# A change to a kernel

A Trainium2 kernel in raw Bass. Each change is traced through the code before it is run; then its result is given, and at the end why.

## The kernel

This version passes the check below. Parts that the changes do not touch are left out, as marked.

~~~python
from contextlib import ExitStack
import concourse.bass as bass
from concourse import mybir
F32 = mybir.dt.float32
BF16 = mybir.dt.bfloat16
ACT = mybir.ActivationFunctionType
ALU = mybir.AluOpType
AX = mybir.AxisListType
P = 128
D = 256
KIN = D // P
H, HD = 16, 16
HPG = 4
HG = H // HPG
CH = 512
TPC = CH // P
HID = 1024
HT = HID // P
NGATE, NSH = 15, 2
TOPK = 3
LN_EPS, RMS_EPS = 1e-5, 1e-6
LEAD = 3
Q_PART = (0, 0, 1, 0, 2, 1)
K_PART = (0, 1, 0, 2, 0, 1)
NPROD = len(Q_PART)
ROWS = NPROD * HD
AUG = ROWS + 3
VSLOTS = 4
E_BANK, O_BANK, M_BANK = 0, 4, 5
M_BANKS = 3
class Steps:
    def __init__(self, sem, per_batch):
        self.sem, self.per_batch, self.n = sem, per_batch, 0
    def did(self, ins):
        ins.then_inc(self.sem, 1)
        self.n += 1
        return self.n
    def wait(self, eng, b, n=None):
        eng.wait_ge(self.sem, b * self.per_batch + (self.n if n is None else n))
def build(nc, io, B, S, totals):
    C = S // CH
    KT = S // P
    U = KT
    NC = HG * C
    assert S % CH == 0 and U > LEAD and NC > 2
    RING_PRO = 4 * (U + LEAD) + 1
    RING_BODY = 4 * U + 1
    RING_STAGE = RING_PRO + (NC - 1) * RING_BODY
    MT_PRO, MT_BODY = 4 * U + 6, 4 * (U - LEAD) + 6
    counts = {}
    with ExitStack() as ctx:
        def sb(name, shape, dt=F32):
            return ctx.enter_context(nc.sbuf_tensor(name, shape, dt))
        def sem(name):
            return ctx.enter_context(nc.semaphore(name))
        ident = sb("ident", [P, P])
        ident_bf = sb("ident_bf", [P, P], BF16)
        wq, wk, wv = (sb(n, [P, KIN, D]) for n in ("wq", "wk", "wv"))
        NOUT = D + NGATE + NSH
        wprs = sb("wprs", [P, KIN, NOUT])
        ak, av, ar, ao = (sb(n, [P, KIN, D]) for n in ("ak", "av", "ar", "ao"))
        wfc = sb("wfc", [P, KIN, HID])
        wmlp = sb("wmlp", [P, HT, D])
        bq, bv, bp = (sb(n, [P, D]) for n in ("bq", "bv", "bp"))
        embs = sb("embs", [P, D])
        brs = sb("brs", [P, NGATE + NSH])
        bk = sb("bk", [P, KIN])
        temp = sb("temp", [P, 4, H])
        mixs, mlps = sb("mixs", [P, D]), sb("mlps", [P, D])
        decay = sb("decay", [P, 2, KIN])
        x_res = sb("x_res", [P, KT, D])
        bn = sb("bn", [P, KT, 6])
        mv = sb("mv", [P, KT, 2])
        rstd = sb("rstd", [P, KT])
        msq = sb("msq", [P, 2, KT])
        k6 = sb("k6", [P, 2 * HPG * S], BF16)
        v_ring = sb("v_ring", [P, VSLOTS, HPG, 2 * HD])
        pmax = sb("pmax", [P, HPG * TPC * C])
        negm = sb("negm", [P, 2, HPG * TPC])
        mparts = sb("mparts", [P, 3 * HPG * TPC], BF16)
        mrow = sb("mrow", [3 * HPG, CH], BF16)
        rden = sb("rden", [P, KT, H])
        rnorm = sb("rnorm", [P, 2, TPC * H])
        newton = sb("newton", [P, TPC * H])
        NG = NGATE + NSH
        lg = sb("lg", [P, KT, NG])
        gsm = sb("gsm", [P, 8, KT])
        sw = sb("sw", [P, KT, NSH])
        top = sb("top", [P, KT, 8])
        R = HT * CH
        work = sb("work", [P, 6 * R])
        assert KT * D <= R and HPG * S <= 2 * R
        def region(first, words=KT * D):
            return work[:, first * R:first * R + words]
        q6 = region(0, HPG * S).bitcast(BF16)
        o_t = region(2, HG * S)
        prob = region(4, 2 * HPG * CH).rearrange("p (s h q) -> p s h q", s=2, h=HPG)
        v_all = region(5).rearrange("p (t d) -> p t d", d=D)
        xn_t = region(2).rearrange("p (k t) -> p k t", k=KIN)
        xn = region(4).rearrange("p (t d) -> p t d", d=D)
        tmp = region(0, 2 * R)
        kf = tmp[:, 0:1024].rearrange("p (a t) -> p a t", a=2)
        kst = tmp[:, 1024:2560].bitcast(BF16).rearrange("p (a r t) -> p a r t", a=2, r=3)
        qn = tmp[:, 2560:3584].rearrange("p (a t) -> p a t", a=2)
        qsq = tmp[:, 3584:4608].rearrange("p (a t) -> p a t", a=2)
        qf = tmp[:, 4608:5632].rearrange("p (a t) -> p a t", a=2)
        qst = tmp[:, 5632:7168].bitcast(BF16).rearrange("p (a r t) -> p a r t", a=2, r=3)
        hn = region(0).rearrange("p (t d) -> p t d", d=D)
        h_t = region(1).rearrange("p (k t) -> p k t", k=KIN)
        y = region(4).rearrange("p (t d) -> p t d", d=D)
        n1 = region(0).rearrange("p (t d) -> p t d", d=D)
        n1_t = region(2).rearrange("p (k t) -> p k t", k=KIN)
        rw = region(3).rearrange("p (k t) -> p k t", k=KIN)
        rt = region(4).rearrange("p (k t) -> p k t", k=KIN)
        x1 = region(5).rearrange("p (t d) -> p t d", d=D)
        ksb = sb("ksb", [P, 2, CH])
        st = sb("st", [P, 2, KIN, CH + 1])
        hid = region(3, 2 * R).rearrange("p (a h t) -> p a h t", a=2, h=HT)
        z_relu = ksb
        ps = ctx.enter_context(nc.psum_tensor("ps", [P, 8, CH], F32))
        k_scr = nc.dram_tensor("k_scr", [3, D, S], BF16, kind="Internal").ap()
        q_scr = nc.dram_tensor("q_scr", [3, D, S], BF16, kind="Internal").ap()
        consts_in = sem("consts_in")
        setup_step = sem("setup_step")
        setup_done = sem("setup_done")
        pool_setup = sem("pool_setup")
# ... lines 127 to 142 left out
        v_slot, pv_done, o_copied = sem("v_slot"), sem("pv_done"), sem("o_copied")
        max_ready, max_free, m_step = sem("max_ready"), sem("max_free"), sem("m_step")
        mrow_ready, mrow_in = sem("mrow_ready"), sem("mrow_in")
        on_ps, hn_ready, ht_ps, ht_sb, y_ps, y_read = (
            sem(n) for n in ("on_ps", "hn_ready", "ht_ps", "ht_sb", "y_ps", "y_read"))
# ... lines 148 to 159 left out
        NCONST = 24
        def waited(eng):
            eng.nop(nofuse=True)
        @block.sync
        def _(sp):
            def tiles(w, n):
                return w.rearrange("(k p) n -> p k n", k=n)
# ... lines 167 to 186 left out
            def load_operands(s, hg):
                half = (hg % 2) * HPG * S
                for r in range(NPROD):
                    for op, scr, part in ((k6, k_scr, K_PART[r]), (q6, q_scr, Q_PART[r])):
                        sp.dma_start(
                            op[HD * r:HD * r + HD, half:half + HPG * S].rearrange("d (h t) -> d h t", h=HPG),
                            scr[part, hg * HPG * HD:(hg + 1) * HPG * HD, :].rearrange("(h d) t -> d h t", h=HPG),
                        ).then_inc(ops_loaded, 16)
            def ffn(s):
# ... lines 196 to 209 left out
                def load_mrow(ch):
                    sp.wait_ge(mrow_ready, s * NC + ch + 1)
                    rows = q6[ROWS:AUG, :].rearrange("r (g t) -> r g t", t=S)
                    sp.dma_start(rows[:, bass.ds(((ch // C) % 2) * HPG, HPG), bass.ds((ch % C) * CH, CH)],
                                 mrow[:, :]).then_inc(mrow_in, 16)
                load_mrow(0)
                for hg in range(HG):
                    with sp.Fori(0, C if hg < HG - 1 else C - 1) as c:
                        load_mrow(hg * C + c + 1)
                    if hg + 2 < HG:
                        sp.wait_ge(qk_ready, 2 * U * (s * NC + (hg + 1) * C))
                        sp.wait_ge(ops_loaded, 32 * NPROD * (s * HG + hg + 2))
                        load_operands(s, hg + 2)
# ... lines 223 to 238 left out
        def _(gp):
# ... lines 240 to 244 left out
            def ffn(b, s):
                for c in range(C):
                    for a in range(KIN):
                        gp.wait_ge(k_read, s * KIN * C + KIN * c + a + 1)
                        pool.did(gp.tensor_tensor(kf[:, a, :], kf[:, a, :], kst[:, a, 0, :], ALU.subtract))
                        pool.wait(gp, b)
                        waited(gp)
                        pool.did(gp.tensor_copy(kst[:, a, 1, :], kf[:, a, :]))
                        pool.wait(gp, b)
                        gp.tensor_tensor(kst[:, a, 2, :], kf[:, a, :], kst[:, a, 1, :], ALU.subtract)\
                          .then_inc(k_parts, 1)
                gp.wait_ge(xn_ready, (s + 1) * C)
# ... lines 257 to 260 left out
                def v_slots(ch, g0):
                    group = gp.snap((ch // C) * (HPG * HD)) if not isinstance(ch, int) else (ch // C) * HPG * HD
                    for u in range(U):
                        gp.wait_ge(pv_done, g0 + u + 1)
                        waited(gp)
                        gp.tensor_copy(v_ring[:, u % VSLOTS, :, 0:HD],
                                       v_all[:, u, bass.ds(group, HPG * HD)]
                                       .rearrange("p (h d) -> p h d", h=HPG)).then_inc(v_slot, 1)
                with gp.Fori(0, NC) as i:
                    v_slots(i, (s * NC + i) * U)
            with gp.Fori(0, B) as b:
                pool.n = 0
# ... lines 273 to 282 left out
        def _(act):
# ... lines 284 to 292 left out
            def guess(b, dst, src):
                act_steps.did(act.activation(dst, src, ACT.Ln))
                act_steps.wait(act, b)
                return act.activation(dst, dst, ACT.Exp, scale=-0.5)
            def transposed(b_c, ps_sem, sb_sem, dst, c):
                for kt in range(KIN):
                    act.wait_ge(ps_sem, b_c * KIN + kt + 1)
                    act.copy(dst[:, kt, c * CH:(c + 1) * CH], ps[:, kt, :]).then_inc(sb_sem, 1)
            def ffn(b, s):
                def parts(c, bank, kind_ps, n0, f, stage, stored, bias, done):
                    for a in range(KIN):
                        act.wait_ge(kind_ps, n0 + a + 1)
                        if c >= 1:
                            act.wait_ge(stored[a], (s * C + c) * 16)
                        act.activation(f[:, a, :], ps[:, bank + a, :], ACT.Identity,
                                       bias=bias[:, a:a + 1] if bias is not None else 0.0)
                        act.activation(stage[:, a, 0, :], ps[:, bank + a, :], ACT.Identity,
                                       bias=bias[:, a:a + 1] if bias is not None else 0.0).then_inc(done, 1)
                act.wait_ge(var_ready, s + 1)
                guess(b, rstd[:, :], mv[:, :, 1]).then_inc(rstd_ready, 1)
                transposed(s * C, xt_ps, xt_sb, xn_t, 0)
                for c in range(C):
# ... lines 315 to 319 left out
                    guess(b, rnorm[:, 1, :], rnorm[:, 0, :]).then_inc(q_rn, 1)
                    parts(c, 4, k_ps, n0, kf, kst, k_stored, bk, k_read)
                    if c + 1 < C:
                        transposed(s * C + c + 1, xt_ps, xt_sb, xn_t, c + 1)
                    parts(c, 0, qt_ps, n0, qf, qst, q_stored, None, qt_read)
                def exp_unit(n, u):
                    for half in range(2):
                        act.wait_ge(qk_ready, 2 * (n * U + u) + half + 1)
                        if half == 0:
                            act.wait_ge(pv_done, n * U + u - 1 + VSLOTS)
                        act.activation(prob[:, u % 2, 2 * half:2 * half + 2, :],
                                       ps[:, E_BANK + 2 * half:E_BANK + 2 * half + 2, :], ACT.Exp)\
                           .then_inc(exp_done, 1)
                def copy_out(i):
                    act.wait_ge(pv_done, (s * NC + i) * U + U + VSLOTS)
                    act.copy(o_t[:, bass.ds(i * CH, CH)], ps[:, O_BANK, :]).then_inc(o_copied, 1)
                exp_unit(s * NC, 0)
                with act.Fori(0, NC - 1) as i:
                    for u in range(1, U):
                        exp_unit(s * NC + i, u)
                    exp_unit(s * NC + i + 1, 0)
                    copy_out(i)
                for u in range(1, U):
                    exp_unit(s * NC + NC - 1, u)
                copy_out(NC - 1)
                for t in range(KT):
                    if t % 2 == 0:
# ... lines 347 to 350 left out
                        if p == 0:
                            continue
                    for tt in ((t - 2, t - 1) if t % 2 == 0 else ()):
                        read_y(s, tt)
                for tt in (KT - 2, KT - 1):
# ... lines 356 to 358 left out
            def read_y(s, t):
                act.wait_ge(y_ps, s * KT + t + 1)
                act.copy(y[:, t, :], ps[:, 4 + t % 4, 0:D])
                act.copy(lg[:, t, :], ps[:, 4 + t % 4, D:NOUT]).then_inc(y_read, 1)
            with act.Fori(0, B) as b:
# ... lines 364 to 374 left out
                for c in range(C):
                    for kt in range(KIN):
                        n = b * KIN * C + KIN * c + kt
                        act.wait_ge(kvr_ps, 2 * n + 1)
                        if c >= 1:
                            act.wait_ge(kv_read, n - KIN + 1)
                        elif True:
                            act.wait_ge(kv_read, b * KIN * C)
                        act.copy(ksb[:, kt, :], ps[:, 2 + kt, :]).then_inc(k_copied, 1)
# ... lines 384 to 395 left out
                def square(n):
                    c, j = divmod(n, HT)
                    act.wait_ge(fc_read, b * HT * C + n + 1)
                    if c >= 2:
                        act.wait_ge(out_ps, b * 2 * C + 2 * (c - 1))
                    act.activation(hid[:, c % 2, j, :], z_relu[:, j % 2, :], ACT.Square, scale=0.5)\
                       .then_inc(hid_ready, 1)
# ... lines 403 to 417 left out
        def _(ve):
# ... lines 419 to 422 left out
            ve.wait_ge(setup_step, 1)
            ve.tensor_tensor(temp[:, 2, :], temp[:, 1, :], temp[:, 3, :], ALU.max).then_inc(setup_step, 1)
            ve.tensor_tensor(ao[:, :, :], ao[:, :, :], mixs[:, :].unsqueeze(1).broadcast_to([P, KIN, D]), ALU.mult)
            ve.tensor_tensor(wmlp[:, :, :], wmlp[:, :, :], mlps[:, :].unsqueeze(1).broadcast_to([P, HT, D]), ALU.mult)
# ... lines 427 to 429 left out
            ve.wait_ge(setup_step, 7)
            ve.scalar_tensor_tensor(temp[:, 0, :], temp[:, 1, :], 0.0, temp[:, 2, :], ALU.max, ALU.add)\
              .then_inc(setup_step, 1)
            ve.wait_ge(setup_step, 8)
            ve.tensor_scalar(temp[:, 0, :], temp[:, 0, :], HD ** -0.5, None, ALU.mult).then_inc(setup_step, 1)
            ve.wait_ge(setup_step, 9)
            ve.tensor_tensor(embs[:, :].rearrange("p (h d) -> p h d", h=H), embs[:, :].rearrange("p (h d) -> p h d", h=H),
                             temp[:, 0, :].unsqueeze(2).broadcast_to([P, H, HD]), ALU.mult).then_inc(setup_step, 1)
            ve.wait_ge(setup_step, 10)
            ve.memset(st[:, :, :, 0:1], 0.0).then_inc(setup_done, 1)
            def link(ins, b):
                dve.did(ins)
                dve.wait(ve, b)
            def statistics(b, src, signal, arrived=None):
                ready = []
                for t in range(KT):
                    if arrived is not None and t % TPC == 0:
                        ve.wait_ge(x_in[t // TPC], (b + 1) * 16)
                    ready.append(dve.did(ve.bn_stats(bn[:, t, :], src[:, t, :])))
                for t in range(KT):
                    dve.wait(ve, b, ready[t])
                    waited(ve)
                    ins = ve.bn_aggr(mv[:, t, :], bn[:, t, :])
                link(ins, b)
                ve.tensor_scalar(mv[:, :, 1], mv[:, :, 1], LN_EPS, None, ALU.add).then_inc(signal, 1)
            def refine(b, y, x, tmp):
                link(ve.tensor_tensor(tmp, x, y, ALU.mult), b)
                link(ve.tensor_tensor(tmp, tmp, y, ALU.mult), b)
                link(ve.tensor_scalar(tmp, tmp, -0.5, 1.5, ALU.mult, ALU.add), b)
                link(ve.tensor_tensor(y, y, tmp, ALU.mult), b)
            def heads(ap, t):
                return ap.rearrange("p (t h d) -> p t h d", t=t, h=H)
            def ffn(b, s, layer):
                statistics(b, x_res, var_ready, arrived=True if layer == 0 else None)
                ve.wait_ge(rstd_ready, s + 1)
                refine(b, rstd[:, :], mv[:, :, 1], newton[:, 0:KT])
                for t in range(KT):
                    ins = ve.tensor_scalar(xn[:, t, :], x_res[:, t, :], mv[:, t, 0:1], rstd[:, t:t + 1],
                                           ALU.subtract, ALU.mult)
                    if t % TPC == TPC - 1:
                        ins.then_inc(xn_ready, 1)
                for c in range(C):
                    for a in range(2):
                        n = s * 2 * C + 2 * c + a
                        ve.wait_ge(q_ps, n + 1)
                        if c >= 1:
                            ve.wait_ge(qt_ps, s * KIN * C + KIN * c)
                        ve.tensor_tensor(qn[:, a, :].rearrange("p (t d) -> p t d", t=2),
                                         ps[:, 2 + a, :].rearrange("p (t d) -> p t d", t=2),
                                         bq[:, :].unsqueeze(1).broadcast_to([P, 2, D]), ALU.add).then_inc(q_added, 1)
                    for a in range(2):
                        ve.wait_ge(q_sq, s * 2 * C + 2 * c + a + 1)
                        last = ve.tensor_reduce(rnorm[:, 0, a * 2 * H:(a + 1) * 2 * H].rearrange("p (t h) -> p t h", t=2),
                                                heads(qsq[:, a, :], 2), AX.X, ALU.add)
                    last.then_inc(q_ss, 1)
                    for a in range(2):
                        n = s * 2 * C + 2 * c + a
                        ve.wait_ge(v_ps, n + 1)
                        ve.tensor_tensor(v_all[:, c * TPC + 2 * a:c * TPC + 2 * a + 2, :],
                                         ps[:, 6 + a, :].rearrange("p (t d) -> p t d", t=2),
                                         bv[:, :].unsqueeze(1).broadcast_to([P, 2, D]), ALU.add).then_inc(v_read, 1)
                    ve.wait_ge(q_rn, s * C + c + 1)
                    refine(b, rnorm[:, 1, :], rnorm[:, 0, :], newton[:, :])
                    by_head = rnorm[:, 1, :].rearrange("p (t h) -> p t h", h=H)
                    link(ve.tensor_tensor(by_head, by_head, temp[:, 0:1, :].broadcast_to([P, TPC, H]), ALU.mult), b)
                    for a in range(2):
                        scale = rnorm[:, 1, a * 2 * H:(a + 1) * 2 * H].rearrange("p (t h) -> p t h", t=2).unsqueeze(3)\
                            .broadcast_to([P, 2, H, HD])
                        k1 = dve.did(ve.tensor_tensor(heads(qn[:, a, :], 2), heads(qn[:, a, :], 2), scale, ALU.mult))
                        dve.wait(ve, b, k1)
                        v2 = qn[:, a, :].rearrange("p (t d) -> p t d", t=2)
                        ve.tensor_tensor(v2, v2, embs[:, :].unsqueeze(1).broadcast_to([P, 2, D]), ALU.add)\
                          .then_inc(q_done, 1)
                    for a in range(KIN):
                        ve.wait_ge(qt_read, s * KIN * C + KIN * c + a + 1)
                        k1 = dve.did(ve.tensor_tensor(qf[:, a, :], qf[:, a, :], qst[:, a, 0, :], ALU.subtract))
                        dve.wait(ve, b, k1)
                        k2 = dve.did(ve.tensor_copy(qst[:, a, 1, :], qf[:, a, :]))
                        dve.wait(ve, b, k2)
                        ve.tensor_tensor(qst[:, a, 2, :], qf[:, a, :], qst[:, a, 1, :], ALU.subtract)\
                          .then_inc(q_parts, 1)
                def elements(base, first, count, mt, chain, tile0):
                    tile = tile0
                    for e in range(count):
                        bank = M_BANK + e % M_BANKS
                        ve.wait_ge(max_ready, base + e + 1)
                        if e == mt:
                            ve.wait_ge(mrow_in, 16 * chain)
                            ve.tensor_copy(mrow[:, :], ps[0:3 * HPG, bank, 0:CH // 2].bitcast(BF16))\
                              .then_inc(mrow_ready, 1)
                            ve.wait_ge(mrow_ready, chain + 1)
                            ve.sem_inc(max_free, 1)
                            continue
                        ve.tensor_reduce(pmax[:, tile:tile + 1], ps[:, bank, :], AX.X, ALU.max).then_inc(max_free, 1)
                        tile += 1
                        if tile == HPG * TPC * C:
                            split_max(chain, base + e + 1)
                            tile = 0
                def split_max(n, taken):
                    k = 5 * n
                    parts = mparts[:, :].rearrange("p (q r h) -> p r h q", r=3, h=HPG)
                    neg = [negm[:, j, :].rearrange("p (h q) -> p h q", h=HPG) for j in range(2)]
                    ve.wait_ge(max_free, taken)
                    ve.tensor_reduce(negm[:, 0, :], pmax[:, :].rearrange("p (x c) -> p x c", c=C), AX.X, ALU.max,
                                     negate=True).then_inc(m_step, 1)
                    ve.wait_ge(m_step, k + 1)
                    ve.tensor_copy(parts[:, 0, :, :], neg[0]).then_inc(m_step, 1)
                    ve.wait_ge(m_step, k + 2)
                    ve.tensor_tensor(neg[1], neg[0], parts[:, 0, :, :], ALU.subtract).then_inc(m_step, 1)
                    ve.wait_ge(m_step, k + 3)
                    ve.tensor_copy(parts[:, 1, :, :], neg[1]).then_inc(m_step, 1)
                    ve.wait_ge(m_step, k + 4)
                    ve.tensor_tensor(parts[:, 2, :, :], neg[1], parts[:, 1, :, :], ALU.subtract).then_inc(m_step, 1)
                    ve.wait_ge(m_step, k + 5)
                elements(s * RING_STAGE, 0, RING_PRO, MT_PRO, s * NC, 0)
                with ve.Fori(0, NC - 1) as i:
                    elements(s * RING_STAGE + RING_PRO + i * RING_BODY, 0, RING_BODY, MT_BODY, s * NC + i + 1, 4 * LEAD)
                for t in range(KT):
                    ve.wait_ge(on_ps, s * KT + t + 1)
                    o = ps[:, t % 2, :].rearrange("p (h e) -> p h e", h=H)
                    k1 = dve.did(ve.reciprocal(rden[:, t, :].unsqueeze(2), o[:, :, HD:HD + 1]))
                    dve.wait(ve, b, k1)
                    ve.tensor_tensor(hn[:, t, :].rearrange("p (h d) -> p h d", h=H), o[:, :, 0:HD],
                                     rden[:, t, :].unsqueeze(2).broadcast_to([P, H, HD]), ALU.mult)\
                      .then_inc(hn_ready, 1)
                ve.wait_ge(y_read, (s + 1) * KT)
                routed, shared = lg[:, :, 0:NGATE], lg[:, :, NGATE:NG]
                col = [gsm[:, j, :].unsqueeze(2) for j in range(8)]
                link(ve.tensor_tensor(lg[:, :, :], lg[:, :, :], brs[:, :].unsqueeze(1).broadcast_to([P, KT, NG]), ALU.add), b)
                ve.tensor_reduce(col[0], routed, AX.X, ALU.max)
                link(ve.tensor_reduce(col[1], shared, AX.X, ALU.max), b)
                link(ve.tensor_tensor(routed, routed, col[0].broadcast_to([P, KT, NGATE]), ALU.subtract), b)
                ve.tensor_tensor(shared, shared, col[1].broadcast_to([P, KT, NSH]), ALU.subtract).then_inc(gate_in, 1)
                ve.wait_ge(gate_exp, s + 1)
                link(ve.tensor_reduce(col[2], routed, AX.X, ALU.add), b)
                dve.did(ve.tensor_reduce(col[3], shared, AX.X, ALU.add))
                for t in range(KT):
                    last = ve.max(top[:, t, :], lg[:, t, 0:NGATE])
                link(last, b)
                link(ve.tensor_reduce(col[4], top[:, :, 0:TOPK], AX.X, ALU.add), b)
                link(ve.reciprocal(gsm[:, 2:4, :], gsm[:, 2:4, :]), b)
                link(ve.tensor_tensor(col[4], col[4], col[2], ALU.mult), b)
                link(ve.tensor_tensor(sw[:, :, :], shared, col[3].broadcast_to([P, KT, NSH]), ALU.mult), b)
                link(ve.tensor_tensor(col[5], sw[:, :, 0:1], sw[:, :, 1:2], ALU.add), b)
                link(ve.tensor_tensor(col[5], col[5], sw[:, :, 0:1], ALU.mult), b)
                link(ve.scalar_tensor_tensor(col[6], col[4], float(TOPK), sw[:, :, 1:2], ALU.mult, ALU.mult), b)
                link(ve.tensor_tensor(col[7], col[5], col[6], ALU.add), b)
                ve.wait_ge(bp_added, s + 1)
                for t in range(KT):
                    last = ve.scalar_tensor_tensor(x_res[:, t, :], y[:, t, :], gsm[:, 7, t:t + 1], x_res[:, t, :],
                                                   ALU.mult, ALU.add)
                    if layer == 1 and t % TPC == TPC - 1:
                        last.then_inc(x_final, 1)
                if layer == 0:
                    link(last, b)
            def inv_rms(b, squares, ready):
                ve.wait_ge(squares, (b + 1) * KT)
                ve.tensor_scalar(msq[:, 0, :], msq[:, 0, :], 1.0 / D, RMS_EPS, ALU.mult, ALU.add).then_inc(ms_ready, 1)
                ve.wait_ge(ready, b + 1)
                refine(b, msq[:, 1, :], msq[:, 0, :], newton[:, 0:KT])
            def recurrence(b):
                statistics(b, x_res, a_var)
                ve.wait_ge(a_rstd, b + 1)
                refine(b, rstd[:, :], mv[:, :, 1], newton[:, 0:KT])
                for t in range(KT):
                    ve.tensor_scalar(x1[:, t, :], x_res[:, t, :], mv[:, t, 0:1], rstd[:, t:t + 1],
                                     ALU.subtract, ALU.mult).then_inc(x1_ready, 1)
                inv_rms(b, sq_done, rms_ready)
                for t in range(KT):
                    last = ve.tensor_scalar(n1[:, t, :], x1[:, t, :], msq[:, 1, t:t + 1], None, ALU.mult)
                    if t % TPC == TPC - 1:
                        last.then_inc(n1_ready, 1)
                def add_mix(c):
                    for a in range(2):
                        ve.wait_ge(mix_ps, b * 2 * C + 2 * c + a + 1)
                        x = x1[:, c * TPC + 2 * a:c * TPC + 2 * a + 2, :]
                        ve.tensor_tensor(x, x, ps[:, a, :].rearrange("p (t d) -> p t d", t=2), ALU.add)\
                          .then_inc(x2_ready, 1)
                for c in range(C):
                    span = slice(c * CH, (c + 1) * CH)
                    kv = [rw[:, kt, span] for kt in range(KIN)]
                    for kt in range(KIN):
                        n = b * KIN * C + KIN * c + kt
                        ve.wait_ge(k_copied, n + 1)
                        dve.did(ve.tensor_tensor(kv[kt], ps[:, 4 + kt, :], ksb[:, kt, :], ALU.mult))
                        dve.wait(ve, b)
                        if c >= 1:
                            dve.did(ve.tensor_copy(st[:, c % 2, kt, 0:1], st[:, (c - 1) % 2, kt, CH:CH + 1]))
                        else:
                            dve.did(ve.memset(st[:, 0, kt, 0:1], 0.0))
                        dve.wait(ve, b)
                        dve.did(ve.tensor_tensor_scan(st[:, c % 2, kt, 1:CH + 1],
                                                      decay[:, 0, kt:kt + 1].broadcast_to([P, CH]), kv[kt],
                                                      st[:, c % 2, kt, 0:1], ALU.mult, ALU.add))
# ... lines 624 to 644 left out
                def add_out(c):
                    for a in range(2):
                        ve.wait_ge(out_ps, b * 2 * C + 2 * c + a + 1)
                        x = x_res[:, c * TPC + 2 * a:c * TPC + 2 * a + 2, :]
                        dve.wait(ve, b)
                        ve.tensor_tensor(x, x, ps[:, 6 + a, :].rearrange("p (t d) -> p t d", t=2), ALU.add)\
                          .then_inc(out_read, 1)
                for c in range(C):
                    for j in range(HT):
                        ve.wait_ge(fc_relu, b * HT * C + HT * c + j + 1)
                        ve.tensor_tensor(z_relu[:, j % 2, :], z_relu[:, j % 2, :], ps[:, 2 + j % 4, :], ALU.add)\
                          .then_inc(fc_read, 1)
                    if c >= 1:
                        add_out(c - 1)
                add_out(C - 1)
                ve.wait_ge(out_read, (b + 1) * 2 * C)
            with ve.Fori(0, B) as b:
                dve.n = 0
                ffn(b, b * 2, 0)
                recurrence(b)
                ffn(b, b * 2 + 1, 1)
            counts["dve"] = dve.n
        @block.tensor
        def _(pe):
            pe.wait_ge(setup_done, 1)
            def transposes(c, src, ready, ready_at, signal, banks=(0, 1)):
                pe.wait_ge(ready, ready_at)
                for kt in range(KIN):
                    for j in range(TPC):
                        last = pe.transpose(ps[:, banks[kt], j * P:(j + 1) * P],
                                            src[:, c * TPC + j, kt * P:(kt + 1) * P], ident[:, :])
                    last.then_inc(signal, 1)
            def natural(c, a, w, acts, bank, signal):
                for j in range(2):
                    t = c * TPC + 2 * a + j
                    for kt in range(KIN):
                        last = pe.matmul(ps[:, bank, j * D:(j + 1) * D], acts[:, kt, t * P:(t + 1) * P], w[:, kt, :],
                                         start=kt == 0, stop=kt == KIN - 1)
                last.then_inc(signal, 1)
            def columns(c, m, w, acts, bank):
                for kt in range(KIN):
                    last = pe.matmul(ps[:, bank, :], w[:, kt, m * P:(m + 1) * P], acts[:, kt, c * CH:(c + 1) * CH],
                                     start=kt == 0, stop=kt == KIN - 1)
                return last
            def ffn(s):
                transposes(0, xn, xn_ready, s * C + 1, xt_ps)
                for c in range(C):
                    n = s * 2 * C + 2 * c
                    pe.wait_ge(xt_sb, n + 2)
                    for a in range(2):
                        if c >= 1:
                            pe.wait_ge(q_added, n - 2 + a + 1)
                        natural(c, a, wq, xn_t, 2 + a, q_ps)
                    for a in range(KIN):
                        if c >= 1:
                            pe.wait_ge(k_read, n - 2 + a + 1)
                        columns(c, a, wk, xn_t, 4 + a).then_inc(k_ps, 1)
                    for a in range(2):
                        if c >= 1:
                            pe.wait_ge(v_read, n - 2 + a + 1)
                        natural(c, a, wv, xn_t, 6 + a, v_ps)
                    if c + 1 < C:
                        if c >= 1:
                            pe.wait_ge(qt_read, n)
                        transposes(c + 1, xn, xn_ready, s * C + c + 2, xt_ps)
                        pe.wait_ge(xt_sb, n + 4)
                    pe.wait_ge(q_done, n + 2)
                    for kt in range(KIN):
                        for j in range(TPC):
                            a, t = divmod(j, 2)
                            last = pe.transpose(ps[:, kt, j * P:(j + 1) * P],
                                                qn[:, a, t * D + kt * P:t * D + (kt + 1) * P], ident[:, :])
                        last.then_inc(qt_ps, 1)
                n = (s + 1) * 2 * C
                for sm in (qt_read, k_read, v_read):
                    pe.wait_ge(sm, n)
                def offsets(ch):
                    at_k = ((ch // C) % 2) * (HPG * S)
                    at_q = at_k + (ch % C) * CH
                    return (at_k, at_q) if isinstance(ch, int) else (pe.snap(at_k), pe.snap(at_q))
                def scores(at, u, half, n):
                    pe.wait_ge(exp_done, 2 * (n * U + u) + half + 1)
                    for h in (2 * half, 2 * half + 1):
                        last = pe.matmul(ps[:, E_BANK + h, :], k6[0:AUG, bass.ds(at[0] + h * S + u * P, P)],
                                         q6[0:AUG, bass.ds(at[1] + h * S, CH)], start=True, stop=True)
                    last.then_inc(qk_ready, 1)
                def element(base, e, mt, m_at, at, tile):
                    back = e - M_BANKS + 1 if e >= M_BANKS else (-1, 0, -2)[e]
                    if not (mt == MT_PRO and e < M_BANKS):
                        pe.wait_ge(max_free, base + back)
                    bank = M_BANK + e % M_BANKS
                    if e == mt:
                        pe.wait_ge(m_step, 5 * m_at + 5)
                        waited(pe)
                        for x in range(TPC):
                            last = pe.transpose(ps[0:3 * HPG, bank, x * P // 2:(x + 1) * P // 2].bitcast(BF16),
                                                mparts[:, x * 3 * HPG:(x + 1) * 3 * HPG], ident_bf[:, :])
                        last.then_inc(max_ready, 1)
                        return
                    x, kc = divmod(tile, C)
                    h, qt = divmod(x, TPC)
                    pe.matmul(ps[:, bank, :], q6[0:ROWS, bass.ds(at[1] + h * S + qt * P, P)],
                              k6[0:ROWS, bass.ds(at[0] + h * S + kc * CH, CH)], start=True, stop=True)\
                      .then_inc(max_ready, 1)
                def products(u, n):
                    pe.wait_ge(exp_done, 2 * (n * U + u) + 4)
                    pe.wait_ge(v_slot, n * U + u + 1)
                    if u == 0:
                        pe.wait_ge(o_copied, n)
                    for h in range(HPG):
                        last = pe.matmul(ps[32 * h:32 * h + 2 * HD, O_BANK, :], v_ring[:, u % VSLOTS, h, :],
                                         prob[:, u % 2, h, :], start=u == 0, stop=u == U - 1)
                    last.then_inc(pv_done, 1)
                NT = HPG * TPC * C
                pe.wait_ge(ops_loaded, 32 * NPROD * (s * HG + 1))
                at0, at1 = offsets(0), offsets(1)
                tile = 0
                for e in range(RING_PRO):
                    first = e < NT
                    if e == NT and 1 // C > 0:
                        pe.wait_ge(ops_loaded, 32 * NPROD * (s * HG + 2))
                    element(s * RING_STAGE, e, MT_PRO, s * NC, at0 if first else at1, tile % NT)
                    tile += e != MT_PRO
                pe.wait_ge(mrow_in, 16 * (s * NC + 1))
                for half in range(2):
                    scores(at0, 0, half, s * NC)
                with pe.Fori(0, NC - 1) as i:
                    n = s * NC + i
                    here, ahead, ahead2 = offsets(i), offsets(i + 1), offsets((i + 2) % NC)
                    base = s * RING_STAGE + RING_PRO + i * RING_BODY
                    tile, e = 4 * LEAD, 0
                    for u in range(U):
                        if u == U - 1:
                            pe.wait_ge(mrow_in, 16 * (n + 2))
                        for half in range(2):
                            if u < U - 1:
                                scores(here, u + 1, half, n)
                            else:
                                scores(ahead, 0, half, n + 1)
                            for _ in range(2 + (u == U - 1 and half == 1)):
                                if tile == NT:
                                    pe.wait_ge(ops_loaded, 32 * NPROD * (s * HG + ((i + 2) % NC) // C + 1))
                                element(base, e, MT_BODY, n + 1, ahead if tile < NT else ahead2, tile % NT)
                                tile += e != MT_BODY
                                e += 1
                        products(u, n)
                n = s * NC + NC - 1
                at = offsets(NC - 1)
                for u in range(U):
                    if u < U - 1:
                        for half in range(2):
                            scores(at, u + 1, half, n)
                    products(u, n)
                pe.wait_ge(o_copied, (s + 1) * NC)
                pe.wait_ge(max_free, (s + 1) * RING_STAGE)
                def turn(t):
                    if t >= 2:
                        pe.wait_ge(hn_ready, s * KT + t - 1)
                    for hg in range(HG):
                        last = pe.transpose(ps[:, t % 2, hg * P:(hg + 1) * P], o_t[:, hg * S + t * P:hg * S + (t + 1) * P],
                                            ident[:, :])
                    last.then_inc(on_ps, 1)
                def back(p):
                    pe.wait_ge(hn_ready, s * KT + 2 * p + 2)
                    if p >= 2:
                        pe.wait_ge(ht_sb, s * (KT // 2) + p - 1)
                    for j in range(2):
                        for kt in range(KIN):
                            last = pe.transpose(ps[:, 2 + p % 2, kt * 2 * P + j * P:kt * 2 * P + (j + 1) * P],
                                                hn[:, 2 * p + j, kt * P:(kt + 1) * P], ident[:, :])
                    last.then_inc(ht_ps, 1)
                def project(t):
                    pe.wait_ge(ht_sb, s * (KT // 2) + t // 2 + 1)
                    if t >= 4:
                        pe.wait_ge(y_read, s * KT + t - 3)
                    for kt in range(KIN):
                        last = pe.matmul(ps[:, 4 + t % 4, 0:NOUT], h_t[:, kt, t * P:(t + 1) * P], wprs[:, kt, :],
                                         start=kt == 0, stop=kt == KIN - 1)
                    last.then_inc(y_ps, 1)
                turn(0)
                turn(1)
                for p in range(KT // 2):
                    if 2 * p + 2 < KT:
                        turn(2 * p + 2)
                        turn(2 * p + 3)
                    back(p)
                    if p >= 1:
                        project(2 * p - 2)
                        project(2 * p - 1)
                project(KT - 2)
                project(KT - 1)
                pe.wait_ge(y_read, (s + 1) * KT)
            def recurrence(b):
                transposes(0, n1, n1_ready, b * C + 1, nt_ps)
                def mix(c):
                    pe.wait_ge(rw_ready, b * KIN * C + KIN * (c + 1))
                    if c + 2 < C:
                        pe.wait_ge(nt_sb, b * KIN * C + KIN * (c + 3))
                    else:
                        pe.wait_ge(nt_sb, (b + 1) * KIN * C)
                    for a in range(2):
                        if c >= 1:
                            pe.wait_ge(x2_ready, b * 2 * C + 2 * (c - 1) + a + 1)
                        natural(c, a, ao, rw, a, mix_ps)
# ... lines 849 to 867 left out
                def down(c):
                    pe.wait_ge(hid_ready, b * HT * C + HT * (c + 1))
                    for a in range(2):
                        if c >= 1:
                            pe.wait_ge(out_read, b * 2 * C + 2 * (c - 1) + a + 1)
                        for j in range(2):
                            t = 2 * a + j
                            for m in range(HT):
                                last = pe.matmul(ps[:, 6 + a, j * D:(j + 1) * D], hid[:, c % 2, m, t * P:(t + 1) * P],
                                                 wmlp[:, m, :], start=m == 0, stop=m == HT - 1)
                        last.then_inc(out_ps, 1)
# ... lines 879 to 896 left out
def kernel(**inputs):
# ... lines 898 to 901 left out
    def arr(name):
        return np.asarray(inputs[name])
    def turned(name):
        return np.ascontiguousarray(arr(name).T)
    def columns_of(*names):
        return np.ascontiguousarray(np.stack([arr(n).reshape(2, 128).T for n in names], axis=1))
# ... lines 908 to 922 left out
    B, S, _ = host["x"].shape
    def program(totals):
        nc = bacc.Bacc("TRN2", target_bir_lowering=False, num_devices=1)
        io = {n: nc.dram_tensor(f"in_{n}", a.shape, _mybir.dt.from_np(a.dtype), kind="ExternalInput").ap()
              for n, a in host.items()}
        io["out"] = nc.dram_tensor("out_0", host["x"].shape, _mybir.dt.float32, kind="ExternalOutput").ap()
        return nc, build(nc, io, B, S, totals)
# ... lines 930 to 935 left out
~~~

## The check

Each version is built for the chip and then run in the instruction-level simulator with its race detector on. The run must end, and the outputs must be finite and agree with the reference within bounds. A version can fail by a data race, a semaphore race, a deadlock, NaN or inf, wrong values, a read of memory that it has not written, or a refusal by the build. The simulator fills memory that was never written with NaN and refuses most reads of bytes that still belong to an earlier tile.

## Change 1, to the kernel above

~~~diff
--- before.py
+++ after.py
@@ -19,7 +19,8 @@
 NGATE, NSH = 15, 2
 TOPK = 3
 LN_EPS, RMS_EPS = 1e-5, 1e-6
-LEAD = 3
+LEAD = 5
+MT_LAG = 7
 Q_PART = (0, 0, 1, 0, 2, 1)
 K_PART = (0, 1, 0, 2, 0, 1)
 NPROD = len(Q_PART)
@@ -46,7 +47,8 @@
     RING_PRO = 4 * (U + LEAD) + 1
     RING_BODY = 4 * U + 1
     RING_STAGE = RING_PRO + (NC - 1) * RING_BODY
-    MT_PRO, MT_BODY = 4 * U + 6, 4 * (U - LEAD) + 6
+    RING_TURN = (RING_BODY - RING_PRO) % M_BANKS
+    MT_PRO, MT_BODY = 4 * U + MT_LAG, 4 * (U - LEAD) + MT_LAG
     counts = {}
     with ExitStack() as ctx:
         def sb(name, shape, dt=F32):
@@ -508,42 +510,44 @@
                         dve.wait(ve, b, k2)
                         ve.tensor_tensor(qst[:, a, 2, :], qf[:, a, :], qst[:, a, 1, :], ALU.subtract)\
                           .then_inc(q_parts, 1)
-                def elements(base, first, count, mt, chain, tile0):
-                    tile = tile0
+                def elements(base, count, mt, n, tile, turn=0):
+                    split = []
                     for e in range(count):
-                        bank = M_BANK + e % M_BANKS
+                        bank = M_BANK + (e + turn) % M_BANKS
                         ve.wait_ge(max_ready, base + e + 1)
                         if e == mt:
-                            ve.wait_ge(mrow_in, 16 * chain)
+                            ve.wait_ge(mrow_in, 16 * n)
                             ve.tensor_copy(mrow[:, :], ps[0:3 * HPG, bank, 0:CH // 2].bitcast(BF16))\
                               .then_inc(mrow_ready, 1)
-                            ve.wait_ge(mrow_ready, chain + 1)
+                            ve.wait_ge(mrow_ready, n + 1)
                             ve.sem_inc(max_free, 1)
                             continue
                         ve.tensor_reduce(pmax[:, tile:tile + 1], ps[:, bank, :], AX.X, ALU.max).then_inc(max_free, 1)
                         tile += 1
                         if tile == HPG * TPC * C:
-                            split_max(chain, base + e + 1)
+                            ve.wait_ge(max_free, base + e + 1)
+                            ve.tensor_reduce(negm[:, 0, :], pmax[:, :].rearrange("p (x c) -> p x c", c=C), AX.X,
+                                             ALU.max, negate=True).then_inc(m_step, 1)
+                            ve.wait_ge(m_step, 5 * n + 1)
+                            split = [0, 1, 2, 3]
                             tile = 0
-                def split_max(n, taken):
-                    k = 5 * n
+                        elif split:
+                            split_max(n, split.pop(0))
+                def split_max(n, step):
                     parts = mparts[:, :].rearrange("p (q r h) -> p r h q", r=3, h=HPG)
                     neg = [negm[:, j, :].rearrange("p (h q) -> p h q", h=HPG) for j in range(2)]
-                    ve.wait_ge(max_free, taken)
-                    ve.tensor_reduce(negm[:, 0, :], pmax[:, :].rearrange("p (x c) -> p x c", c=C), AX.X, ALU.max,
-                                     negate=True).then_inc(m_step, 1)
-                    ve.wait_ge(m_step, k + 1)
-                    ve.tensor_copy(parts[:, 0, :, :], neg[0]).then_inc(m_step, 1)
-                    ve.wait_ge(m_step, k + 2)
-                    ve.tensor_tensor(neg[1], neg[0], parts[:, 0, :, :], ALU.subtract).then_inc(m_step, 1)
-                    ve.wait_ge(m_step, k + 3)
-                    ve.tensor_copy(parts[:, 1, :, :], neg[1]).then_inc(m_step, 1)
-                    ve.wait_ge(m_step, k + 4)
-                    ve.tensor_tensor(parts[:, 2, :, :], neg[1], parts[:, 1, :, :], ALU.subtract).then_inc(m_step, 1)
-                    ve.wait_ge(m_step, k + 5)
-                elements(s * RING_STAGE, 0, RING_PRO, MT_PRO, s * NC, 0)
+                    ve.wait_ge(m_step, 5 * n + 1 + step)
+                    if step == 0:
+                        ve.tensor_copy(parts[:, 0, :, :], neg[0]).then_inc(m_step, 1)
+                    if step == 1:
+                        ve.tensor_tensor(neg[1], neg[0], parts[:, 0, :, :], ALU.subtract).then_inc(m_step, 1)
+                    if step == 2:
+                        ve.tensor_copy(parts[:, 1, :, :], neg[1]).then_inc(m_step, 1)
+                    if step == 3:
+                        ve.tensor_tensor(parts[:, 2, :, :], neg[1], parts[:, 1, :, :], ALU.subtract).then_inc(m_step, 1)
+                elements(s * RING_STAGE, RING_PRO, MT_PRO, s * NC, 0, RING_TURN)
                 with ve.Fori(0, NC - 1) as i:
-                    elements(s * RING_STAGE + RING_PRO + i * RING_BODY, 0, RING_BODY, MT_BODY, s * NC + i + 1, 4 * LEAD)
+                    elements(s * RING_STAGE + RING_PRO + i * RING_BODY, RING_BODY, MT_BODY, s * NC + i + 1, 4 * LEAD)
                 for t in range(KT):
                     ve.wait_ge(on_ps, s * KT + t + 1)
                     o = ps[:, t % 2, :].rearrange("p (h e) -> p h e", h=H)
@@ -728,11 +732,11 @@
                         last = pe.matmul(ps[:, E_BANK + h, :], k6[0:AUG, bass.ds(at[0] + h * S + u * P, P)],
                                          q6[0:AUG, bass.ds(at[1] + h * S, CH)], start=True, stop=True)
                     last.then_inc(qk_ready, 1)
-                def element(base, e, mt, m_at, at, tile):
-                    back = e - M_BANKS + 1 if e >= M_BANKS else (-1, 0, -2)[e]
+                def element(base, e, mt, m_at, at, tile, turn=0):
+                    back = e - M_BANKS + 1 if e >= M_BANKS else -((RING_BODY - 1 - e) % M_BANKS)
                     if not (mt == MT_PRO and e < M_BANKS):
                         pe.wait_ge(max_free, base + back)
-                    bank = M_BANK + e % M_BANKS
+                    bank = M_BANK + (e + turn) % M_BANKS
                     if e == mt:
                         pe.wait_ge(m_step, 5 * m_at + 5)
                         waited(pe)
@@ -763,7 +767,7 @@
                     first = e < NT
                     if e == NT and 1 // C > 0:
                         pe.wait_ge(ops_loaded, 32 * NPROD * (s * HG + 2))
-                    element(s * RING_STAGE, e, MT_PRO, s * NC, at0 if first else at1, tile % NT)
+                    element(s * RING_STAGE, e, MT_PRO, s * NC, at0 if first else at1, tile % NT, RING_TURN)
                     tile += e != MT_PRO
                 pe.wait_ge(mrow_in, 16 * (s * NC + 1))
                 for half in range(2):
~~~

### Trace

1. Diff, in order:
 - Constants: LEAD 3 to 5, new MT_LAG = 7.
 - New RING_TURN; MT_PRO and MT_BODY use MT_LAG.
 - `elements` on Vector: bank gains `turn`, `first` is dropped, and the split is spread over later elements (pmax, negm, mparts, m_step, max_free).
 - `split_max` does one of four steps per call, and its final wait `k + 5` goes.
 - The calls pass RING_TURN in the prologue only.
 - `element` on PE: `back` for e < 3 becomes a formula, and bank gains `turn` (PSUM banks 5 to 7).
 - The PE prologue call passes RING_TURN.

2. Size. S is not printed. The old `back` tuple (-1, 0, -2) fits a body of length 2 mod 3, hence U = 16 or U = 4. The layout, with `KT * D <= R` and `HPG * S <= 2 * R`, is exactly full at S = 2048. So U = 16, C = 4, NC = 16, NT = 64 is taken. At U = 4 the assert `U > LEAD` would refuse; this remains a small doubt, because kernel is partly left out.

3. Counts. RING_PRO = 4*21+1 = 85, RING_BODY = 65, RING_STAGE = 85 + 15*65 = 1060. RING_TURN = (65-85) % 3 = 1. MT_PRO = 71, MT_BODY = 4*11+7 = 51. Both lie inside their counts and they differ, so `mt == MT_PRO` still identifies the prologue.

4. Do banks stay separated at the seams? Prologue e = 82, 83, 84 use indices (e+1)%3 = 2, 0, 1. Body e = 62, 63, 64 use 2, 0, 1. Both end alike, and each body starts at 0, 1, 2. The new `back` for e = 0, 1, 2 is -(64%3), -(63%3), -(62%3) = -1, 0, -2. Body e = 0 on index 0 needs the second-last element consumed, count base-1; e = 1 needs base; e = 2 needs base-2. All match. For e >= 3, count base+e-2 means element e-3, the last user of that bank, was consumed. Vector uses the same `(e + turn) % M_BANKS`, so each reads the bank PE wrote.

5. Prologue e = 0, 1, 2 take banks 6, 7, 5 with no max_free wait. Earlier users are k in 4 and 5 and v in 6 and 7. PE first waits qt_read, k_read and v_read for `(s + 1) * 2 * C`. The previous stage ended with `max_free, (s + 1) * RING_STAGE`, 1060 per stage. One reduce or one `sem_inc` per element gives exactly that.

6. Tiles. Vector prologue: e = 0..63 fill pmax 0..63, then tile is 0. Elements 64..84 without 71 are 20 tiles, so tile = 20 = 4*LEAD at the body. Body: e = 0..43 fill columns 20..63; e = 44..64 without 51 again make 20. PE starts its body at tile 20, switches to ahead2 at tile 64 (e = 44), and ends at 84. Both sides agree on a middle trip and on the last.

7. Is pmax overwritten before its reduction reads it? At tile 64 the code runs `ve.wait_ge(max_free, base + e + 1)`, which covers all writes to pmax, then reduces, then waits `m_step, 5 * n + 1`. Only then can e = 64 (or 44) write column 0. The write after read is ordered by the completion wait, and the read after write by max_free. The Trainium skill's Vector page warns that DRAIN does not make same-engine reads safe; real waits stand here.

8. Spread steps, chain n: step 0 at e = 64 waits 5n+1, step 1 at 65 waits 5n+2, step 2 at 66 waits 5n+3, step 3 at 67 waits 5n+4 and raises 5n+5. In the body they sit at e = 44..47. The list is empty before mt (71 or 51), so no step is skipped by `continue`. Each step's input is waited for by its own wait.

9. The removed wait on k+5: who now orders step 3 with later work? PE waits `m_step, 5 * m_at + 5` before the transposes, and its max_ready for mt is waited by Vector before copying to mrow. Vector is thus past step 3 through PE before the next chain's reduction. So the next increment, 5(n+1)+1, cannot stand in for a missing one. Next-chain writes to mparts follow the transposes' completion by the same max_ready. Rewriting negm[0] follows its readers, and negm[1] follows step 3. No m_step value can be met by two increments.

10. Can PE and Vector block one another at mt? In the prologue PE stops at e = 71 until step 3 is done; step 3 needs max_ready for e = 67, already issued. PE's e = 68..70 need max_free for e = 65..67. Vector delivers these, because its steps wait only on its own m_step. In the body, step 3 follows e = 47 and PE stops at 51. No cycle.

11. The mrow chain. At mt Vector waits `mrow_in, 16 * n`, meaning the DMA of the earlier chain has read mrow; SP issues that once mrow_ready reaches n. PE waits `mrow_in, 16 * (n + 2)` at u = 15, after 60 elements; mt = 51 falls in u = 12. In the prologue the mrow_in wait follows all 85 elements. Neither waits on something PE issues later.

12. Does the longer lead read operands too early? At tile 64 PE waits ops_loaded for the group of (i+2)%NC. Group hg+2 first appears at i = 4(hg+2)-2. SP loads it once mrow_ready covers chunk 4(hg+1), from body i = 4(hg+1)-1, and once scores of group hg are complete. That is about three bodies earlier, so there is no deadlock. Group hg's max matmuls end before that mrow_ready, so the overwrite is safe. Prologue tiles 64..83 use chunk 1, still group 0 and already waited for.

13. The last body, i = 14, takes ahead2 = chunk 0. It reads half 0, initialised and holding group 2, 20 surplus tiles instead of 12. Nothing reduces them; the next stage refills all 64 columns. q6 is reused for hn only by Vector writes, after its elements have consumed every such matmul. `rows` writes touch q6[96:99], while max matmuls read 0:96, so they do not overlap.

14. Operands and space. No new buffer exists, and the instructions are the old ones with the same operands. `split_max` is defined before any call of `elements`, and both call sites match the new parameters.

15. Weighing: the seam of banks and the dropped m_step wait were the riskiest. The bank seam is closed by `-((RING_BODY - 1 - e) % M_BANKS)` with RING_TURN = 1. The split is closed by PE's wait on `5 * m_at + 5` and the max_ready that follows. The early rewrite of pmax is closed by `ve.wait_ge(m_step, 5 * n + 1)`. The remaining doubt is the unprinted S. The forecast is that the version passes.

Verdict before the run: it passes the check (chance of passing: 91 in 100).

### Result

The version passed the check.

## Why change 1 passed

A near version failed with a data race:

~~~text
PsumBankConflict: PSUM bank conflict (core 0): PE WRITE(ps) and the earlier DVE READ(ps) both use PSUM bank 5, partitions 0-31, and nothing orders them: the earlier instruction is DVE instruction #238 and engine PE is only synchronized with DVE instructions through #237.
Prior Instruction I-4245 : DVE TensorReduce wait:S[max_ready]>=R[DVE_tmp_4242] out=[dt.float32@pmax_set+19:[[64, 128], [1, 1]]] in=[dt.float32@ps_set+2560:[[4096, 128], [1, 512]]] op=AluOpType.max axis=AxisListType.X  update:S[max_free]++1
[cut]
~~~

From that version to this one:

~~~diff
--- before.py
+++ after.py
@@ -48,4 +48,5 @@
     RING_BODY = 4 * U + 1
     RING_STAGE = RING_PRO + (NC - 1) * RING_BODY
+    RING_TURN = (RING_BODY - RING_PRO) % M_BANKS
     MT_PRO, MT_BODY = 4 * U + MT_LAG, 4 * (U - LEAD) + MT_LAG
     counts = {}
@@ -510,8 +511,8 @@
                         ve.tensor_tensor(qst[:, a, 2, :], qf[:, a, :], qst[:, a, 1, :], ALU.subtract)\
                           .then_inc(q_parts, 1)
-                def elements(base, count, mt, n, tile):
+                def elements(base, count, mt, n, tile, turn=0):
                     split = []
                     for e in range(count):
-                        bank = M_BANK + e % M_BANKS
+                        bank = M_BANK + (e + turn) % M_BANKS
                         ve.wait_ge(max_ready, base + e + 1)
                         if e == mt:
@@ -545,5 +546,5 @@
                     if step == 3:
                         ve.tensor_tensor(parts[:, 2, :, :], neg[1], parts[:, 1, :, :], ALU.subtract).then_inc(m_step, 1)
-                elements(s * RING_STAGE, RING_PRO, MT_PRO, s * NC, 0)
+                elements(s * RING_STAGE, RING_PRO, MT_PRO, s * NC, 0, RING_TURN)
                 with ve.Fori(0, NC - 1) as i:
                     elements(s * RING_STAGE + RING_PRO + i * RING_BODY, RING_BODY, MT_BODY, s * NC + i + 1, 4 * LEAD)
@@ -732,9 +733,9 @@
                                          q6[0:AUG, bass.ds(at[1] + h * S, CH)], start=True, stop=True)
                     last.then_inc(qk_ready, 1)
-                def element(base, e, mt, m_at, at, tile):
-                    back = e - M_BANKS + 1 if e >= M_BANKS else (-1, 0, -2)[e]
+                def element(base, e, mt, m_at, at, tile, turn=0):
+                    back = e - M_BANKS + 1 if e >= M_BANKS else -((RING_BODY - 1 - e) % M_BANKS)
                     if not (mt == MT_PRO and e < M_BANKS):
                         pe.wait_ge(max_free, base + back)
-                    bank = M_BANK + e % M_BANKS
+                    bank = M_BANK + (e + turn) % M_BANKS
                     if e == mt:
                         pe.wait_ge(m_step, 5 * m_at + 5)
@@ -767,5 +768,5 @@
                     if e == NT and 1 // C > 0:
                         pe.wait_ge(ops_loaded, 32 * NPROD * (s * HG + 2))
-                    element(s * RING_STAGE, e, MT_PRO, s * NC, at0 if first else at1, tile % NT)
+                    element(s * RING_STAGE, e, MT_PRO, s * NC, at0 if first else at1, tile % NT, RING_TURN)
                     tile += e != MT_PRO
                 pe.wait_ge(mrow_in, 16 * (s * NC + 1))
~~~

The seam between the ring's prologue and its Fori body could most easily have broken. With LEAD = 5 and U = 16, `RING_PRO` is 85 and `RING_BODY` is 65.

The near version used `e % M_BANKS` in both. Prologue e = 84 then sat in bank 5, as did body e = 0. For e = 0, `back` is -1, so PE waited only for max_free = base - 1, which is element 83. The message shows this pair. DVE reads `ps_set+2560`, and 2560 = 5 * 512 is bank 5. It writes `pmax_set+19`, the twentieth tile after the wrap and so the prologue's last, while PE is synchronized one instruction short.

`RING_TURN` = (65 - 85) % 3 = 1 moves e = 82, 83, 84 to banks 7, 5, 6, the order in which e = 62, 63, 64 of a body end. The waits base - 1, base and base - 2 then each name the bank's last reader. Both engines take the same turn. The new `back` formula gives the old tuple's values, so the turn is the repair.

At LEAD = 3 the prologue had 77 elements. Both 77 and 65 are 2 mod 3, so the seam agreed by itself.

The rule, that a write must be ordered after another engine's read of that bank, comes from the message. The Trainium skill's PSUM page supports it by bank and quadrant.

On a chip. No chip run of this version is shown, and a pass in the simulator leaves that open.

The trace in hindsight. The forecast was right, and step 4 decided it: the last prologue banks and the three `back` values recount correctly.

Step 13 is false in "Nothing reduces them". Vector reduces all 20 surplus tiles into pmax columns 0 to 19. What never happens is the final reduction to negm over them, and the next stage overwrites those columns.

Steps 7 to 10 close the spread split: pmax by `5 * n + 1`, and the dropped last wait by PE's `5 * m_at + 5` and max_ready.

Step 2 inferred S, which is not printed. The message's pmax row of 64 elements gives HPG * TPC * C = 64, so C = 4 and S = 2048. This settles the doubt.

To carry over. When a change alters the length of a prologue that feeds a rotating PSUM ring, take both lengths modulo the bank count. Then check, for the first body elements, that each wait covers the last reader of that bank.
